# A change to a kernel

A Trainium2 kernel in raw Bass. Each change is traced through the code before it is run; then its result is given, and at the end why.

## The inputs

From the reference program:

~~~python
kernel_name = 'mk_lm_tower_d1_tok_ids256_r4_c5d1f5'
~~~

The reference program's inputs, by name, type and shape:

~~~text
x: int32 [2, 2048]
L0_tok_a_n: float32 [50257, 64]
L0_tok_b_n: float32 [50257, 64]
L0_tok_rule_transform: float32 [100, 64, 64]
L0_tok_token_rules: int32 [50257]
L0_tok_proj_w: float32 [64, 64]
L0_tok_proj_b: float32 [64]
L0_attn_key_matrices: float32 [8, 64, 64]
L0_attn_query_matrices: float32 [8, 64, 64]
L0_attn_value_in_matrices: float32 [8, 64, 64]
L0_attn_value_out_matrices: float32 [8, 64, 64]
L0_ffn_Wq_pk: float32 [64, 512]
L0_ffn_pk_keys: float32 [2, 64, 8, 32]
L0_ffn_Wq: float32 [64, 512]
L0_ffn_keys_table: float32 [32768, 64]
L0_ffn_values_table: float32 [32768, 64]
L0_ffn_Wo: float32 [512, 64]
~~~

## The kernel

This version passes the check below. Parts that the changes do not touch are left out, as marked.

~~~python
import math
from contextlib import ExitStack
import numpy as np
import concourse.bass as bass
from concourse import mybir
F32 = mybir.dt.float32
BF16 = mybir.dt.bfloat16
I32 = mybir.dt.int32
U32 = mybir.dt.uint32
ALU = mybir.AluOpType
ACT = mybir.ActivationFunctionType
AX = mybir.AxisListType.X
P = 128
BANK = 512
BLK = BANK // P
EPS = 1e-5
LOWEST = -3.0e38
TOPK = 16
RSQRT_SEED = 0x5F3759DF
ROUND = 1.5 * 2.0**23
def two_pi_parts():
    c1 = np.float32(6.28125)
    c2 = np.float32(np.floor((2 * math.pi - float(c1)) * 2.0**26) / 2.0**26)
    c3 = np.float32(2 * math.pi - float(c1) - float(c2))
    return float(c1), float(c2), float(c3)
def staircase():
    runs, at = [], 0
    for a in range(TOPK):
        n = TOPK // (a + 1)
        if runs and runs[-1][2] == n:
            runs[-1][1] += 1
        else:
            runs.append([a, 1, n, at])
        at += n
    return runs, at
def lm_block(nc, x, a_n, b_n, rule_transform, token_rules, proj_w, proj_b, key_m, query_m, vin_m,
             vout_m, wq_pk, pk_keys, wq, keys_table, values_table, wo, out):
    NB, S = x.shape
    T = S // P
    VOCAB, D = a_n.shape
    H = key_m.shape[0]
    PAIRS = H // 2
    NRULES = rule_transform.shape[0]
    RC = NRULES // 2
    MG = 5
    RG = RC // MG
    NKEYS = pk_keys.shape[1]
    ROWS = keys_table.shape[0]
    HROWS = ROWS // H
    NP = 2 * H
    RUNS, NC = staircase()
    SLOTS = 4
    EQH = 2
    LEAD = 3
    RING = LEAD + 1
    GT = 4
    CODE = 2 * ROWS
    assert CODE * NC < 2**24
    RS = RG // 5
    assert LEAD == 3 and T > 2 * LEAD
    assert H == 8 and RG == 5 * RS and H // EQH == 4
    assert D == 64 and NKEYS == D and NRULES % (2 * MG) == 0
    kv_table = nc.dram_tensor("kv_table", [ROWS, 2 * D], F32, kind="Internal").ap()
    plan = [("embed", 0), ("rows", 0)]
    rows_beside = lambda t: 0 < t and t + 1 < T
    def plan_front(t):
        if t < T:
            if (t + 1) % GT == 0 and t + 1 < T:
                plan.append(("embed", (t + 1) // GT))
            plan.append(("front", t))
    for t in range(LEAD):
        plan_front(t)
        plan.append(("choice", t))
        if t == 0:
            plan.append(("rows", 1))
    for t in range(T):
        if t:
            plan.append(("back", t - 1))
        plan_front(t + LEAD)
    plan.append(("back", T - 1))
    def choice_beside(att, t, head):
        if head % 2 == 0 and att == 2 and t + LEAD < T:
            return t + LEAD, head // 2
        if head % 2 == 0 and (att == 1 and t > LEAD or att == 2 and t == T - LEAD):
            return (t - 1 if att == 1 else T - 1), H // 2 + head // 2
    heads_at = {}
    for t in range(T):
        if t == 0:
            places = ([("front", 1, h) for h in (5, 7)] + [("front", 2, h) for h in (1, 2, 4, 6)] +
                      [("front", 3, h) for h in (1, 3)])
        elif t == 1:
            places = [("back", 0, h) for h in (0, 1, 3, 5)] + [("front", 4, h) for h in (1, 3, 5, 7)]
        elif t + LEAD < T:
            places = ([("back", t - 1, h) for h in (1, 3, 5, 7)] +
                      [("front", t + LEAD, h) for h in (1, 3, 5, 7)])
        elif t < T - 1:
            places = [("back", t - 1, h) for h in range(H)]
        else:
            places = [("back", t - 1, h) for h in (1, 3, 5, 7)] + [("back", t, h) for h in (3, 3, 5, 5)]
        for h in range(H):
            heads_at.setdefault(places[h], []).append((t, h))
    order = [(1 if what == "front" else 2, t) for what, t in plan if what in ("front", "back")]
    n_chunks = lambda t: (t + BLK) // BLK
    first_chunk, first_head, CHUNKS = {}, {}, 0
    for n, at in enumerate(order):
        first_chunk[at], first_head[at] = CHUNKS, n * H
        CHUNKS += H * n_chunks(at[1])
    with ExitStack() as ctx:
        def sb(name, shape, dt=F32):
            return ctx.enter_context(nc.sbuf_tensor(name, shape, dt))
        def sem(name):
            return ctx.enter_context(nc.semaphore(name))
# ... lines 113 to 126 left out
        A = sb("A", [P, NP * NKEYS])
        Wq = sb("Wq", [P, H * D])
        projT = sb("projT", [P, 2 * D])
        projb = sb("projb", [P, 1])
        ident = sb("ident", [P, P])
# ... lines 132 to 144 left out
        h1 = sb("h1", [P, RING, D])
        stats = sb("stats", [P, 6])
        meanvar = sb("meanvar", [P, 2])
        rs = sb("rs", [P, 4])
        xd = sb("xd", [P, 2, D])
        x2T = sb("x2T", [P, P])
        qT2 = sb("qT2", [P, RING, PAIRS, P])
        q1 = sb("q1", [P, H, P])
        q2 = sb("q2", [P, H, P])
        work = sb("work", [P, EQH * TOPK * NC])
# ... lines 155 to 165 left out
        G = sb("G", [P, SLOTS, TOPK, 2 * D])
# ... lines 167 to 175 left out
        bank = [ctx.enter_context(nc.psum_tensor(f"bank{i}", [P, BANK], F32)) for i in range(8)]
        SB, TB, VB, FB = bank[0:4], bank[4], bank[5:7], bank[7]
# ... lines 178 to 191 left out
        s_fT = sem("fourier_transposed"); s_fTs = sem("fourier_transposed_in_sbuf")
# ... lines 193 to 202 left out
        s_x2 = sem("x2_ready"); s_x2T = sem("x2_transposed"); s_x2Ts = sem("x2T_in_sbuf")
        s_sim = sem("pk_scores"); s_sims = sem("pk_scores_in_sbuf")
        s_q2 = sem("q2"); s_q2s = sem("q2_in_sbuf")
        s_fd = sem("final_less_max"); s_fe = sem("final_exp")
        s_row = sem("rows_chosen")
# ... lines 208 to 212 left out
        with nc.Block() as setup:
            @setup.sync
            def _(sp):
                def load(dst, src):
                    sp.dma_start(dst, src).then_inc(s_wload, 16)
# ... lines 218 to 235 left out
                def step(ins):
                    steps[0] += 1
                    ins.then_inc(s_pool, 1)
                    pool.wait_ge(s_pool, steps[0])
# ... lines 240 to 255 left out
            @setup.scalar
            def _(act):
                act.wait_ge(s_wload, 16 * 11)
                act.wait_ge(s_rules, 32)
                act.dma_start(kv_table[:, 0:D], keys_table).then_inc(s_table, 16)
                act.dma_start(kv_table[:, D:2 * D], values_table).then_inc(s_table, 16)
                act.wait_ge(s_wT, 1)
                act.wait_ge(s_zero, 1)
                for dst, src in ((KT, SB[0]), (QT, SB[1]), (VinT, SB[2])):
                    nc.scalar.copy(dst, src[0:D, :])
# ... lines 266 to 272 left out
                last.then_inc(s_wTs, 1)
                act.wait_ge(s_wP, 1)
                nc.scalar.copy(M1[0:D, :], SB[0][0:D, :])
                nc.scalar.copy(WX1[0:D, :, 0:D], SB[1][0:D, :].rearrange("p (n e) -> p n e", e=D))
# ... lines 277 to 279 left out
            @setup.tensor
            def _(pe):
                pe.wait_ge(s_wload, 16 * 11)
                pe.wait_ge(s_const, 1)
                i64 = ident[0:D, 0:D]
                for n in range(H):
# ... lines 286 to 289 left out
                for c in range(4):
                    nc.tensor.transpose(SB[3][:, c * D:(c + 1) * D], rawWpk[:, c * P:(c + 1) * P], i64)
                    nc.tensor.transpose(SB[3][:, 256 + c * D:256 + (c + 1) * D], rawPk[:, c * P:(c + 1) * P], i64)
                nc.tensor.transpose(TB[0:D, 0:D], rawProj[:, 0:D], i64).then_inc(s_wT, 1)
                pe.wait_ge(s_wTs, 1)
                for n in range(H):
                    c = slice(n * D, (n + 1) * D)
# ... lines 297 to 301 left out
                last.then_inc(s_wP, 1)
                pe.wait_ge(s_wPs, 1)
                pe.wait_ge(s_rules, 32)
            @setup.vector
            def _(dve):
                for zero in (M1[D:P, :], A[D:P, :], Wq[D:P, :], projT[D:P, :], fT[D:P, :], q1[:], q2[:], WX1[:], WX2[:]):
                    last = nc.vector.memset(zero, 0.0)
                last.then_inc(s_cleared, 1)
                dve.wait_ge(s_cleared, 1)
                nc.vector.memset(WX1[D:D + 1, :, D:D + 1], 1.0)
                nc.vector.memset(WX2[D:D + 1, :, D:D + 1], 1.0)
                nc.vector.memset(pkD, 0.0).then_inc(s_zero, 1)
                nc.vector.memset(x1[:, :, D:D + 1], 1.0)
                nc.vector.memset(v2[:, :, :, D:D + 1], 1.0)
        def batch(b):
            with nc.Block() as block:
                @block.sync
                def _(sp):
                    x_tiles = x.rearrange("b (t p) -> b p t", p=P)
                    out_tiles = out.rearrange("b (t p) e -> b t p e", p=P)
                    with nc.allow_non_contiguous_dma(reason="one id for each partition"):
                        sp.dma_start(ids[:], x_tiles[bass.ds(b, 1), :, :].rearrange("o p t -> p (o t)")).then_inc(s_ids, 16)
                    for t in range(T):
                        sp.wait_ge(s_h, order.index((2, t)) + 1)
                        sp.dma_start(out_tiles[bass.ds(b, 1), t, :, :].rearrange("o p e -> p (o e)"),
                                     obuf[:, t % 2, :]).then_inc(s_out[t % 2], 16)
                    for n in range(2):
                        sp.wait_ge(s_out[n], 16 * T // 2)
                @block.gpsimd
                def _(pool):
                    def embedding(g):
                        if g >= 2:
                            pool.wait_ge(s_fT, GT * (g - 1))
                        for j in range(GT):
                            t = g * GT + j
                            at = bass.IndirectOffsetOnAxis(ap=ids[:, t:t + 1].bitcast(U32), axis=0)
                            e = g % 2
                            pool.indirect_dma_start(e_a[:, e, j, :], None, a_n, at).then_inc(s_emb[e], 16)
                            pool.indirect_dma_start(e_b[:, e, j, :], None, b_n, at).then_inc(s_emb[e], 16)
                            pool.indirect_dma_start(rule_i[:, e, j:j + 1], None, token_rules.unsqueeze(1), at).then_inc(s_emb[e], 16)
                    pool.wait_ge(s_ids, 16)
                    embedding(0)
                    embedding(1)
                    pool.wait_ge(s_table, 32)
                    for t in range(T):
                        g = (t + LEAD + 1) // GT
                        if (t + LEAD + 1) % GT == 0 and 2 <= g < T // GT:
                            embedding(g)
                        pool.wait_ge(s_row, t + 1)
                        for h in range(H):
                            n = t * H + h
# ... lines 353 to 366 left out
                def _(act):
                    def attention(att, t):
                        g0, n0, n = first_chunk[att, t], first_head[att, t], n_chunks(t)
                        widths = [min(BLK, t + 1 - BLK * c) * P for c in range(n)]
                        total = H * n
                        def copy_probsT(k):
                            g, width = g0 + k, widths[k % n]
                            act.wait_ge(s_tr, g + 1)
                            if g >= 2:
                                act.wait_ge(s_pv, g - 1)
                            nc.scalar.copy(probsT[:, g % 2, 0:width], TB[:, 0:width]).then_inc(s_pt, 1)
                        def copy_zT(h):
                            act.wait_ge(s_pv, g0 + (h + 1) * n)
                            if n0 + h >= 2:
                                act.wait_ge(s_y, n0 + h - 1)
                            nc.scalar.copy(zT[:, h % 2, :], VB[h % 2][0:D + 1, 0:P]).then_inc(s_zTs, 1)
                        def new_keys(k):
                            if att == 2 and k < total and k % (2 * n) == 0:
                                copy_pair(t, k // (2 * n), g0 + k)
                        for k in range(min(4, total)):
                            new_keys(k)
                        for k in range(total + 2):
                            if n > 1 and 1 <= k <= total:
                                copy_probsT(k - 1)
                            if k < total:
                                h, c, g = k // n, k % n, g0 + k
                                if c == 0:
                                    beside(att, t, h)
                                    act.wait_ge(s_max, n0 + h + 1)
                                if g >= 4:
                                    act.wait_ge(s_tr, g - 3)
                                nc.scalar.activation(probs[:, g % 4, 0:widths[c]], SB[g % 4][:, 0:widths[c]], ACT.Exp,
                                                     bias=nmax[:, h:h + 1]).then_inc(s_exp, 1)
                            if n == 1 and 1 <= k <= total:
                                copy_probsT(k - 1)
                            new_keys(k + 4)
                            if k >= 2 and (k - 1) % n == 0:
                                copy_zT((k - 1) // n - 1)
                    def copy_pair(t, c, g):
                        act.wait_ge(s_comb, t * H + 2 * c + 2)
                        hs = slice(2 * c, 2 * c + 2)
                        nc.scalar.copy(k_rows[:, c * P:(c + 1) * P].rearrange("p (h f) -> p h f", f=D),
                                       kv[:, hs, 0:D]).then_inc(s_ks, 1)
                        nc.scalar.copy(v2[:, t, hs, 0:D], kv[:, hs, D:2 * D]).then_inc(s_vs, 1)
                        act.wait_ge(s_kT, t * PAIRS + c + 1)
                        nc.scalar.copy(k2T[:, c, t * P:(t + 1) * P], SB[g % 4][:, 0:P]).then_inc(s_kTs, 1)
                    def embed(g):
                        act.wait_ge(s_angle, g + 1)
                        nc.scalar.activation(trig[:, 2:4, :, :], trig[:, 2:4, :, :], ACT.Sin).then_inc(s_trig, 1)
                    def row_step(t, step):
                        done = t + 1
                        if step == 0:
                            act.wait_ge(s_fT, done)
                            nc.scalar.copy(fT[0:D, :], FB[0:D, 0:P]).then_inc(s_fTs, 1)
                        elif step == 1:
                            act.wait_ge(s_base, done)
                            if t:
                                act.wait_ge(s_mask, t * RG)
                            nc.scalar.activation(base2[:], FB[:, P:2 * P], ACT.Identity, bias=projb[:, 0:1])
                            nc.scalar.activation(rule_row[:], FB[:, 2 * P:3 * P], ACT.Identity,
                                                 bias=half[:, 0:1]).then_inc(s_bases, 1)
                        elif step == 7:
                            act.wait_ge(s_ruled, done * RG)
                            nc.scalar.copy(hT[:], FB[0:D, 0:P]).then_inc(s_hTs, 1)
                    def rows_end(t):
                        act.wait_ge(s_xT, t + 1)
                        nc.scalar.copy(x1T[:, t * P:(t + 1) * P], FB[:, 2 * P:3 * P]).then_inc(s_xTs, 1)
                    def choice_step(t, step):
                        if step == 4:
                            act.wait_ge(s_fd, t + 1)
                            w = weight[:, t % RING, :, :]
                            nc.scalar.activation(w, w, ACT.Exp).then_inc(s_fe, 1)
                    def beside(att, t, h):
                        if att == 1 and rows_beside(t):
                            row_step(t + 1, h)
                        if att == 2 and h == 7 and t + LEAD < T:
                            choice_step(t + LEAD, 4)
                    def front(t):
                        done = t + 1
                        act.wait_ge(s_q1, done)
                        for r in range(2):
                            rows = slice(r * D, (r + 1) * D)
                            last = nc.scalar.copy(q1[rows, r:H:2, :], FB[rows, :].rearrange("p (c q) -> p c q", q=P))
                        last.then_inc(s_q1s, 1)
                        attention(1, t)
                        if rows_beside(t):
                            rows_end(t + 1)
                        act.wait_ge(s_x2T, done)
                        nc.scalar.copy(x2T[:], FB[:, 0:P]).then_inc(s_x2Ts, 1)
                        act.wait_ge(s_sim, done)
                        if t:
                            act.wait_ge(s_row, t)
                        for n in range(2):
                            last = nc.scalar.copy(work[:, n * BANK:(n + 1) * BANK], SB[n][:, :])
                        last.then_inc(s_sims, 1)
                        act.wait_ge(s_q2, done)
                        nc.scalar.mul(qT2[:, t % RING, :, :], FB[:, :].rearrange("p (c q) -> p c q", q=P),
                                      float(D) ** -0.5).then_inc(s_q2s, 1)
                    def back(t):
                        act.wait_ge(s_q2s, t + 1)
                        for r in range(2):
                            rows = slice(r * D, (r + 1) * D)
                            last = nc.scalar.copy(q2[rows, r:H:2, :], qT2[rows, t % RING, :, :])
                        last.then_inc(s_q2p, 1)
                        attention(2, t)
                    for what, t in plan:
                        if what == "embed":
                            embed(t)
                        elif what == "rows":
                            for step in range(H):
                                row_step(t, step)
                            rows_end(t)
                        elif what == "choice":
                            for step in range(H):
                                choice_step(t, step)
                        elif what == "front":
                            front(t)
                        elif what == "back":
                            back(t)
                @block.tensor
                def _(pe):
                    def attention(att, t):
                        g0, n0, n = first_chunk[att, t], first_head[att, t], n_chunks(t)
                        blocks = [min(BLK, t + 1 - BLK * c) for c in range(n)]
                        total = H * n
                        def scores(k):
                            h, c, g = k // n, k % n, g0 + k
                            if g >= 4:
                                pe.wait_ge(s_exp, g - 3)
                            if att == 2 and k % (2 * n) == 0:
                                pair = h // 2
                                pe.wait_ge(s_ks, t * PAIRS + pair + 1)
                                nc.tensor.transpose(SB[g % 4][:, 0:P], k_rows[:, pair * P:(pair + 1) * P],
                                                    ident[:]).then_inc(s_kT, 1)
                                pe.wait_ge(s_vs, t * PAIRS + pair + 1)
                                pe.wait_ge(s_kTs, t * PAIRS + pair + 1)
                            keys = slice(c * BANK, c * BANK + blocks[c] * P)
                            q = (q1 if att == 1 else q2)[:, h, :]
                            k_all = x1T[:, keys] if att == 1 else k2T[:, h // 2, keys]
                            diagonal = c == n - 1
                            last = nc.tensor.matmul(SB[g % 4][:, 0:blocks[c] * P], q, k_all, start=True, stop=not diagonal)
                            if diagonal:
                                last = nc.tensor.matmul(SB[g % 4][:, (blocks[c] - 1) * P:blocks[c] * P], ident_bf[:],
                                                        mask[:], start=False, stop=True)
                            last.then_inc(s_qk, 1)
                        def transposes(k):
                            g = g0 + k
                            pe.wait_ge(s_exp, g + 1)
                            if g >= 1:
                                pe.wait_ge(s_pt, g)
                            for j in range(blocks[k % n]):
                                last = nc.tensor.transpose(TB[:, j * P:(j + 1) * P],
                                                           probs[:, g % 4, j * P:(j + 1) * P], ident[:])
                            last.then_inc(s_tr, 1)
                        def weigh_values(k):
                            h, c, g = k // n, k % n, g0 + k
                            pe.wait_ge(s_pt, g + 1)
                            if c == 0 and n0 + h >= 2:
                                pe.wait_ge(s_acc, n0 + h - 1)
                            for j in range(blocks[c]):
                                at = c * BLK + j
                                v = x1[:, at, :] if att == 1 else v2[:, at, h, :]
                                last = nc.tensor.matmul(VB[h % 2][0:D + 1, 0:P], v, probsT[:, g % 2, j * P:(j + 1) * P],
                                                        start=at == 0, stop=at == t)
                            last.then_inc(s_pv, 1)
                        def project(h):
                            pe.wait_ge(s_zTs, n0 + h + 1)
                            nc.tensor.matmul(VB[h % 2][:, 0:D + 1], zT[:, h % 2, :], (WX1 if att == 1 else WX2)[:, h, :],
                                             start=True, stop=True).then_inc(s_y, 1)
                        for k in range(min(4, total)):
                            scores(k)
                        for k in range(total + 2):
                            values_first = n > 1 and k % n == 0
                            if values_first and k:
                                weigh_values(k - 1)
                            if k < total:
                                if k % n == 0 and att == 1 and rows_beside(t):
                                    row_step(t + 1, k // n)
                                transposes(k)
                            if k + 4 < total:
                                scores(k + 4)
                            if 1 <= k <= total and not values_first:
                                weigh_values(k - 1)
                            if k >= 2 and (k - 1) % n == 0:
                                project((k - 1) // n - 1)
                        pe.wait_ge(s_h, order.index((att, t)) + 1)
                    def row_step(t, step):
                        done = t + 1
                        if step == 0:
                            if t % GT == 0:
                                pe.wait_ge(s_four, t // GT + 1)
                            nc.tensor.transpose(FB[0:D, 0:P], e_a[:, t // GT % 2, t % GT, :], ident[:]).then_inc(s_fT, 1)
                        elif step == 1:
                            pe.wait_ge(s_fTs, done)
                            nc.tensor.matmul(FB[:, P:2 * P], projT[:], fT[:], start=True, stop=True)
                            nc.tensor.matmul(FB[:, 2 * P:3 * P], rule_of[:, t:t + 1].to_broadcast([P, P]), ident[:],
                                             start=True, stop=True).then_inc(s_base, 1)
                        elif step < 7:
                            for g in range((step - 2) * RS, (step - 1) * RS):
                                pe.wait_ge(s_mask, t * RG + g + 1)
                                for j in range(MG):
                                    c = g * MG + j
                                    last = nc.tensor.matmul(FB[0:D, 0:P], rules[:, c, :], masked[:, g % 2, j, :],
                                                            start=c == 0, stop=c == RC - 1)
                                last.then_inc(s_ruled, 1)
                        elif step == 7:
                            pe.wait_ge(s_hTs, done)
                            nc.tensor.transpose(FB[:, P:P + D], hT[:], ident[0:D, 0:D]).then_inc(s_h0, 1)
                    def rows_end(t):
                        pe.wait_ge(s_xd, t + 1)
                        nc.tensor.transpose(FB[:, 2 * P:3 * P], xd[:].rearrange("p r f -> p (r f)"), ident[:]).then_inc(s_xT, 1)
                        pe.wait_ge(s_xTs, t + 1)
                    def front(t):
                        done = t + 1
                        for c in range(PAIRS):
                            last = nc.tensor.matmul(FB[:, c * P:(c + 1) * P], M1[:, c * P:(c + 1) * P],
                                                    x1T[:, t * P:(t + 1) * P], start=True, stop=True)
                        last.then_inc(s_q1, 1)
                        pe.wait_ge(s_q1s, done)
                        attention(1, t)
                        if rows_beside(t):
                            rows_end(t + 1)
                        pe.wait_ge(s_x2, done)
                        nc.tensor.transpose(FB[:, 0:P], xd[:].rearrange("p r f -> p (r f)"), ident[:]).then_inc(s_x2T, 1)
                        pe.wait_ge(s_x2Ts, done)
                        for n in range(2):
                            last = nc.tensor.matmul(SB[n][:, :], x2T[:], A[:, n * BANK:(n + 1) * BANK], start=True, stop=True)
                        last.then_inc(s_sim, 1)
                        for c in range(PAIRS):
                            last = nc.tensor.matmul(FB[:, c * P:(c + 1) * P], Wq[:, c * P:(c + 1) * P], x2T[:],
                                                    start=True, stop=True)
                        last.then_inc(s_q2, 1)
                        pe.wait_ge(s_sims, done)
                        pe.wait_ge(s_q2s, done)
                    def back(t):
                        pe.wait_ge(s_q2p, t + 1)
                        attention(2, t)
                    for what, t in plan:
                        if what == "rows":
                            for step in range(H):
                                row_step(t, step)
                            rows_end(t)
                        elif what == "front":
                            front(t)
                        elif what == "back":
                            back(t)
                @block.vector
                def _(dve):
                    steps = [0]
                    def link(ins):
                        steps[0] += 1
                        ins.then_inc(s_dve, 1)
                        dve.wait_ge(s_dve, steps[0])
                    V = nc.vector
                    def divide_ids():
# ... lines 622 to 624 left out
                        hi, lo = float(VOCAB // 256 * 256), float(VOCAB % 256)
                        dve.wait_ge(s_ids, 16)
                        link(V.tensor_copy(f, ids[:]))
                        link(V.tensor_scalar(r0, f, inv, None, ALU.mult))
# ... lines 629 to 636 left out
                    def embed(g):
# ... lines 638 to 646 left out
                        link(V.scalar_tensor_tensor(cs, sn, -1.0, sn, ALU.mult, ALU.max))
                        V.tensor_scalar(cs, cs, -1.0, math.pi / 2, ALU.mult, ALU.add).then_inc(s_angle, 1)
                        dve.wait_ge(s_trig, g + 1)
                        dve.wait_ge(s_emb[g % 2], 16 * 3 * GT * (g // 2 + 1))
                        a, bb = e_a[:, g % 2, :, :], e_b[:, g % 2, :, :]
                        V.tensor_tensor(a, a, cs, ALU.mult)
                        link(V.tensor_tensor(bb, bb, sn, ALU.mult))
                        V.tensor_copy(rule_of[:, g * GT:(g + 1) * GT], rule_i[:, g % 2, :])
                        V.tensor_tensor(a, a, bb, ALU.add).then_inc(s_four, 1)
                    def layernorm_scale(src):
                        v, y, u = rs[:, 0:1], rs[:, 1:2], rs[:, 2:3]
                        link(V.bn_stats(stats[:], src))
                        link(V.bn_aggr(meanvar[:], stats[:]))
                        link(V.tensor_scalar(v, meanvar[:, 1:2], EPS, None, ALU.add))
                        link(V.tensor_scalar(u.bitcast(I32), v.bitcast(I32), 1, None, ALU.logical_shift_right))
                        link(V.tensor_scalar(y.bitcast(I32), u.bitcast(I32), -1.0, float(RSQRT_SEED), ALU.mult, ALU.add))
                        for _ in range(3):
                            link(V.tensor_scalar(u, y, y, v, ALU.mult, ALU.mult))
                            link(V.tensor_scalar(u, u, -0.5, 1.5, ALU.mult, ALU.add))
                            link(V.tensor_tensor(y, y, u, ALU.mult))
                    def combine_at(stage, tile, place):
                        for t, h in heads_at.get((stage, tile, place), ()):
                            n = t * H + h
                            slot = n % SLOTS
                            uses = len(range(slot, T * H, SLOTS))
                            if t:
                                dve.wait_ge(s_ks, (t - 1) * PAIRS + h // 2 + 1)
                                dve.wait_ge(s_vs, (t - 1) * PAIRS + h // 2 + 1)
                            dve.wait_ge(s_g[slot], 256 * (n // SLOTS + 1))
                            w = weight[:, t % RING, h, :].unsqueeze(2).to_broadcast([P, TOPK, 2 * D])
                            rows = G[:, slot, :, :]
                            link(V.tensor_tensor(rows, rows, w, ALU.mult))
                            last = V.tensor_reduce(kv[:, h, :], rows.rearrange("p r f -> p f r"), AX, ALU.add)
                            last.then_inc(s_comb, 1)
                    def attention(att, t):
                        g0, n0, n = first_chunk[att, t], first_head[att, t], n_chunks(t)
                        widths = [min(BLK, t + 1 - BLK * c) * P for c in range(n)]
                        before, total = (h0[:], h1[:, t % RING, :]) if att == 1 else (h1[:, t % RING, :], obuf[:, t % 2, :])
                        def add(h):
                            dve.wait_ge(s_y, n0 + h + 1)
                            y = VB[h % 2]
                            link(V.reciprocal(rec[:, h % 2:h % 2 + 1], y[:, D:D + 1]))
                            last = V.scalar_tensor_tensor(total, y[:, 0:D], rec[:, h % 2:h % 2 + 1],
                                                          total if h else before, ALU.mult, ALU.add)
                            last.then_inc(s_acc, 1)
                            dve.wait_ge(s_acc, n0 + h + 1)
                        for h in range(H + 2):
                            if h < H:
                                for c in range(n):
                                    g = g0 + h * n + c
                                    dve.wait_ge(s_qk, g + 1)
                                    dst = nmax[:, h:h + 1] if n == 1 else mx[:, h % 2, c:c + 1]
                                    last = V.tensor_reduce(dst, SB[g % 4][:, 0:widths[c]], AX, ALU.max, negate=n == 1)
                                if n > 1:
                                    link(last)
                                    last = V.tensor_reduce(nmax[:, h:h + 1], mx[:, h % 2, 0:n], AX, ALU.max, negate=True)
                                last.then_inc(s_max, 1)
                            if att == 1 and rows_beside(t) and h <= H:
                                row_step(t + 1, h)
                            if h < H and choice_beside(att, t, h):
                                choice_step(*choice_beside(att, t, h))
                            combine_at("front" if att == 1 else "back", t, h)
                            if h >= 2:
                                add(h - 2)
                        nc.vector.sem_inc(s_h, 1)
                    def top8(values, largest, index, rank, n):
                        ranks = slice(rank, rank + 8)
                        for j in range(n):
                            last = V.max(largest[:, j, ranks], values[:, j, :])
                        link(last)
                        for j in range(n):
                            last = V.max_index(index[:, j, ranks], largest[:, j, ranks], values[:, j, :])
                        if rank + 8 < TOPK:
                            for j in range(n):
                                last = V.match_replace(values[:, j, :], largest[:, j, ranks], values[:, j, :], LOWEST)
                        link(last)
                    def row_step(t, step):
                        done = t + 1
                        if 1 <= step < 6:
                            dve.wait_ge(s_bases, done)
                            for g in range((step - 1) * RS, step * RS):
                                if t * RG + g >= 2:
                                    dve.wait_ge(s_ruled, t * RG + g - 1)
                                for j in range(MG):
                                    last = V.scalar_tensor_tensor(masked[:, g % 2, j, :], rule_row[:],
                                                                  2.0 * (g * MG + j), base2[:], ALU.is_equal, ALU.mult)
                                last.then_inc(s_mask, 1)
                        elif step == 8:
                            dve.wait_ge(s_h0, done)
                            link(V.tensor_copy(h0[:], FB[:, P:P + D]))
                            layernorm_scale(h0[:])
                            V.tensor_scalar(xd[:], h0[:].unsqueeze(1).to_broadcast([P, 2, D]), meanvar[:, 0:1],
                                            rs[:, 1:2], ALU.subtract, ALU.mult)
                            V.tensor_scalar(x1[:, t, 0:D], h0[:], meanvar[:, 0:1], rs[:, 1:2],
                                            ALU.subtract, ALU.mult).then_inc(s_xd, 1)
                    def front(t):
                        attention(1, t)
                        h = h1[:, t % RING, :]
                        layernorm_scale(h)
                        if rows_beside(t):
                            dve.wait_ge(s_xT, t + 2)
                        V.tensor_scalar(xd[:], h.unsqueeze(1).to_broadcast([P, 2, D]), meanvar[:, 0:1], rs[:, 1:2],
                                        ALU.subtract, ALU.mult).then_inc(s_x2, 1)
                    def choice_step(t, step):
                        done = t + 1
                        w = weight[:, t % RING, :, :]
                        if step == 0:
                            dve.wait_ge(s_sims, done)
                            top8(scores_pk, sv, si, 0, NP)
                        elif step == 1:
                            top8(scores_pk, sv, si, 8, NP)
                            s0, s1, i0, i1 = sv[:, 0:H, :], sv[:, H:NP, :], si[:, 0:H, :], si[:, H:NP, :]
                            link(V.scalar_tensor_tensor(jrow[:], i1, float(NKEYS), head_row[:], ALU.mult, ALU.add))
                            for a, rows, n, at in RUNS:
                                for dst, left, right in ((cand, s0, s1), (cand_row, i0, jrow)):
                                    if rows == 1:
                                        o, l, r = (dst[:, :, at:at + n], left[:, :, a:a + 1].to_broadcast([P, H, n]),
                                                   right[:, :, 0:n])
                                    else:
                                        shape = [P, H, rows, n]
                                        o = dst[:, :, at:at + rows * n].rearrange("p h (a b) -> p h a b", b=n)
                                        l = left[:, :, a:a + rows].unsqueeze(3).to_broadcast(shape)
                                        r = right[:, :, 0:n].unsqueeze(2).to_broadcast(shape)
                                    last = V.tensor_tensor(o, l, r, ALU.add)
                            link(last)
                            link(V.tensor_tensor(cand_row[:], cand_row[:], place[:].unsqueeze(1).to_broadcast([P, H, NC]),
                                                 ALU.add))
                        elif step == 2:
                            top8(cand, fv, fpos, 0, H)
                        elif step == 3:
                            top8(cand, fv, fpos, 8, H)
                            V.tensor_tensor(w, fv[:], fv[:, :, 0:1].to_broadcast([P, H, TOPK]), ALU.subtract).then_inc(s_fd, 1)
                            link(V.tensor_scalar(fcode[:], fpos[:], float(CODE), None, ALU.mult))
                        else:
                            hs = slice((step - 4) * EQH, (step - 3) * EQH)
                            far = work[:].rearrange("p (h r c) -> p h r c", h=EQH, c=NC)
                            shape = [P, EQH, TOPK, NC]
                            link(V.tensor_tensor(far, cand_row[:, hs, :].unsqueeze(2).to_broadcast(shape),
                                                 fcode[:, hs, :].unsqueeze(3).to_broadcast(shape), ALU.subtract))
                            link(V.tensor_reduce(fcode[:, hs, :], far, AX, ALU.min, apply_absolute_value=True))
                        if step == 7:
                            dve.wait_ge(s_fe, done)
                            link(V.tensor_reduce(wsum[:], w, AX, ALU.add))
                            link(V.reciprocal(wsum[:], wsum[:]))
                            link(V.tensor_tensor(w, w, wsum[:].unsqueeze(2).to_broadcast([P, H, TOPK]), ALU.mult))
                            V.tensor_copy(row_u[:, t % RING, :], fcode[:].rearrange("p h r -> p (h r)")).then_inc(s_row, 1)
                    def back(t):
                        if t >= 2:
                            dve.wait_ge(s_out[t % 2], 16 * (t // 2))
                        attention(2, t)
                    divide_ids()
                    for what, t in plan:
                        if what == "embed":
                            embed(t)
                        elif what == "rows":
                            for step in range(H + 1):
                                row_step(t, step)
                        elif what == "choice":
                            for step in range(H):
                                choice_step(t, step)
                        elif what == "front":
                            front(t)
                        elif what == "back":
                            back(t)
        with nc.Fori(0, NB) as b:
            batch(b)
            nc.all_engine_barrier(sems_to_clear=batch_sems)
_INS = ["x", "L0_tok_a_n", "L0_tok_b_n", "L0_tok_rule_transform", "L0_tok_token_rules", "L0_tok_proj_w",
        "L0_tok_proj_b", "L0_attn_key_matrices", "L0_attn_query_matrices", "L0_attn_value_in_matrices",
        "L0_attn_value_out_matrices", "L0_ffn_Wq_pk", "L0_ffn_pk_keys", "L0_ffn_Wq", "L0_ffn_keys_table",
        "L0_ffn_values_table", "L0_ffn_Wo"]
def kernel(**inputs):
    import numpy as _np
# ... lines 820 to 824 left out
    for name in _INS:
        a = _np.ascontiguousarray(inputs[name])
        arrays[f"in_{name}"] = a
        args.append(nc.dram_tensor(f"in_{name}", a.shape, _mybir.dt.from_np(a.dtype), kind="ExternalInput").ap())
    b, s = inputs["x"].shape
    out = nc.dram_tensor("out_rows", (b, s, inputs["L0_tok_a_n"].shape[1]), _mybir.dt.float32, kind="ExternalOutput").ap()
# ... lines 831 to 834 left out
~~~

## The check

Each version is built for the chip and then run in the instruction-level simulator with its race detector on. The run must end, and the outputs must be finite and agree with the reference within bounds. A version can fail by a data race, a semaphore race, a deadlock, NaN or inf, wrong values, a read of memory that it has not written, or a refusal by the build. The simulator fills memory that was never written with NaN and refuses most reads of bytes that still belong to an earlier tile.

## Change 1, to the kernel above

~~~diff
--- before.py
+++ after.py
@@ -70,6 +70,7 @@
             plan.append(("front", t))
     for t in range(LEAD):
         plan_front(t)
+        plan.append(("queries", t))
         plan.append(("choice", t))
         if t == 0:
             plan.append(("rows", 1))
@@ -78,9 +79,10 @@
             plan.append(("back", t - 1))
         plan_front(t + LEAD)
     plan.append(("back", T - 1))
+    queries_beside = lambda att, t, head: att == 2 and t + LEAD < T and head < 5
     def choice_beside(att, t, head):
-        if head % 2 == 0 and att == 2 and t + LEAD < T:
-            return t + LEAD, head // 2
+        if head >= 4 and att == 2 and t + LEAD < T:
+            return t + LEAD, head - 4
         if head % 2 == 0 and (att == 1 and t > LEAD or att == 2 and t == T - LEAD):
             return (t - 1 if att == 1 else T - 1), H // 2 + head // 2
     heads_at = {}
@@ -91,7 +93,7 @@
         elif t == 1:
             places = [("back", 0, h) for h in (0, 1, 3, 5)] + [("front", 4, h) for h in (1, 3, 5, 7)]
         elif t + LEAD < T:
-            places = ([("back", t - 1, h) for h in (1, 3, 5, 7)] +
+            places = ([("back", t - 1, h) for h in (1, 2, 3, 5)] +
                       [("front", t + LEAD, h) for h in (1, 3, 5, 7)])
         elif t < T - 1:
             places = [("back", t - 1, h) for h in range(H)]
@@ -439,8 +441,10 @@
                     def beside(att, t, h):
                         if att == 1 and rows_beside(t):
                             row_step(t + 1, h)
-                        if att == 2 and h == 7 and t + LEAD < T:
-                            choice_step(t + LEAD, 4)
+                        if queries_beside(att, t, h):
+                            query_step(t + LEAD, h)
+                        if h == 1 and choice_beside(att, t, 0) and choice_beside(att, t, 0)[1] == 4:
+                            choice_step(choice_beside(att, t, 0)[0], 4)
                     def front(t):
                         done = t + 1
                         act.wait_ge(s_q1, done)
@@ -451,17 +455,20 @@
                         attention(1, t)
                         if rows_beside(t):
                             rows_end(t + 1)
-                        act.wait_ge(s_x2T, done)
-                        nc.scalar.copy(x2T[:], FB[:, 0:P]).then_inc(s_x2Ts, 1)
-                        act.wait_ge(s_sim, done)
-                        if t:
-                            act.wait_ge(s_row, t)
-                        for n in range(2):
-                            last = nc.scalar.copy(work[:, n * BANK:(n + 1) * BANK], SB[n][:, :])
-                        last.then_inc(s_sims, 1)
-                        act.wait_ge(s_q2, done)
-                        nc.scalar.mul(qT2[:, t % RING, :, :], FB[:, :].rearrange("p (c q) -> p c q", q=P),
-                                      float(D) ** -0.5).then_inc(s_q2s, 1)
+                    def query_step(t, step):
+                        if step == 1:
+                            act.wait_ge(s_x2T, t + 1)
+                            nc.scalar.copy(x2T[:], FB[:, 0:P]).then_inc(s_x2Ts, 1)
+                        elif step in (2, 3):
+                            part = step - 2
+                            act.wait_ge(s_sim, 2 * t + part + 1)
+                            if t:
+                                act.wait_ge(s_row, t)
+                            nc.scalar.copy(work[:, part * BANK:(part + 1) * BANK], FB[:, :]).then_inc(s_sims, 1)
+                        elif step == 4:
+                            act.wait_ge(s_q2, t + 1)
+                            nc.scalar.mul(qT2[:, t % RING, :, :], FB[:, :].rearrange("p (c q) -> p c q", q=P),
+                                          float(D) ** -0.5).then_inc(s_q2s, 1)
                     def back(t):
                         act.wait_ge(s_q2s, t + 1)
                         for r in range(2):
@@ -479,6 +486,9 @@
                         elif what == "choice":
                             for step in range(H):
                                 choice_step(t, step)
+                        elif what == "queries":
+                            for step in range(5):
+                                query_step(t, step)
                         elif what == "front":
                             front(t)
                         elif what == "back":
@@ -542,6 +552,8 @@
                             if k < total:
                                 if k % n == 0 and att == 1 and rows_beside(t):
                                     row_step(t + 1, k // n)
+                                if k % n == 0 and queries_beside(att, t, k // n):
+                                    query_step(t + LEAD, k // n)
                                 transposes(k)
                             if k + 4 < total:
                                 scores(k + 4)
@@ -578,6 +590,8 @@
                         pe.wait_ge(s_xTs, t + 1)
                     def front(t):
                         done = t + 1
+                        if t:
+                            pe.wait_ge(s_q2s, t)
                         for c in range(PAIRS):
                             last = nc.tensor.matmul(FB[:, c * P:(c + 1) * P], M1[:, c * P:(c + 1) * P],
                                                     x1T[:, t * P:(t + 1) * P], start=True, stop=True)
@@ -586,18 +600,24 @@
                         attention(1, t)
                         if rows_beside(t):
                             rows_end(t + 1)
-                        pe.wait_ge(s_x2, done)
-                        nc.tensor.transpose(FB[:, 0:P], xd[:].rearrange("p r f -> p (r f)"), ident[:]).then_inc(s_x2T, 1)
-                        pe.wait_ge(s_x2Ts, done)
-                        for n in range(2):
-                            last = nc.tensor.matmul(SB[n][:, :], x2T[:], A[:, n * BANK:(n + 1) * BANK], start=True, stop=True)
-                        last.then_inc(s_sim, 1)
-                        for c in range(PAIRS):
-                            last = nc.tensor.matmul(FB[:, c * P:(c + 1) * P], Wq[:, c * P:(c + 1) * P], x2T[:],
-                                                    start=True, stop=True)
-                        last.then_inc(s_q2, 1)
-                        pe.wait_ge(s_sims, done)
-                        pe.wait_ge(s_q2s, done)
+                    def query_step(t, step):
+                        if step == 1:
+                            pe.wait_ge(s_x2, t + 1)
+                            nc.tensor.transpose(FB[:, 0:P], xd[:].rearrange("p r f -> p (r f)"), ident[:]).then_inc(s_x2T, 1)
+                        elif step in (2, 3):
+                            part = step - 2
+                            if part == 0:
+                                pe.wait_ge(s_x2Ts, t + 1)
+                            else:
+                                pe.wait_ge(s_sims, 2 * t + 1)
+                            nc.tensor.matmul(FB[:, :], x2T[:], A[:, part * BANK:(part + 1) * BANK],
+                                             start=True, stop=True).then_inc(s_sim, 1)
+                        elif step == 4:
+                            pe.wait_ge(s_sims, 2 * t + 2)
+                            for c in range(PAIRS):
+                                last = nc.tensor.matmul(FB[:, c * P:(c + 1) * P], Wq[:, c * P:(c + 1) * P], x2T[:],
+                                                        start=True, stop=True)
+                            last.then_inc(s_q2, 1)
                     def back(t):
                         pe.wait_ge(s_q2p, t + 1)
                         attention(2, t)
@@ -606,6 +626,9 @@
                             for step in range(H):
                                 row_step(t, step)
                             rows_end(t)
+                        elif what == "queries":
+                            for step in range(5):
+                                query_step(t, step)
                         elif what == "front":
                             front(t)
                         elif what == "back":
@@ -701,13 +724,15 @@
                                     link(last)
                                     last = V.tensor_reduce(nmax[:, h:h + 1], mx[:, h % 2, 0:n], AX, ALU.max, negate=True)
                                 last.then_inc(s_max, 1)
+                            if h >= 2:
+                                add(h - 2)
                             if att == 1 and rows_beside(t) and h <= H:
                                 row_step(t + 1, h)
+                            if queries_beside(att, t, h):
+                                query_step(t + LEAD, h)
                             if h < H and choice_beside(att, t, h):
                                 choice_step(*choice_beside(att, t, h))
                             combine_at("front" if att == 1 else "back", t, h)
-                            if h >= 2:
-                                add(h - 2)
                         nc.vector.sem_inc(s_h, 1)
                     def top8(values, largest, index, rank, n):
                         ranks = slice(rank, rank + 8)
@@ -741,17 +766,19 @@
                                             ALU.subtract, ALU.mult).then_inc(s_xd, 1)
                     def front(t):
                         attention(1, t)
-                        h = h1[:, t % RING, :]
-                        layernorm_scale(h)
-                        if rows_beside(t):
-                            dve.wait_ge(s_xT, t + 2)
-                        V.tensor_scalar(xd[:], h.unsqueeze(1).to_broadcast([P, 2, D]), meanvar[:, 0:1], rs[:, 1:2],
-                                        ALU.subtract, ALU.mult).then_inc(s_x2, 1)
+                    def query_step(t, step):
+                        if step == 0:
+                            h = h1[:, t % RING, :]
+                            layernorm_scale(h)
+                            if rows_beside(t):
+                                dve.wait_ge(s_xT, t + 2)
+                            V.tensor_scalar(xd[:], h.unsqueeze(1).to_broadcast([P, 2, D]), meanvar[:, 0:1], rs[:, 1:2],
+                                            ALU.subtract, ALU.mult).then_inc(s_x2, 1)
                     def choice_step(t, step):
                         done = t + 1
                         w = weight[:, t % RING, :, :]
                         if step == 0:
-                            dve.wait_ge(s_sims, done)
+                            dve.wait_ge(s_sims, 2 * done)
                             top8(scores_pk, sv, si, 0, NP)
                         elif step == 1:
                             top8(scores_pk, sv, si, 8, NP)
@@ -804,6 +831,9 @@
                         elif what == "choice":
                             for step in range(H):
                                 choice_step(t, step)
+                        elif what == "queries":
+                            for step in range(5):
+                                query_step(t, step)
                         elif what == "front":
                             front(t)
                         elif what == "back":
~~~

### Trace

1. The diff, in order.
- Plan: `("queries", t)` is placed between `front` and `choice` for t = 0, 1, 2.
- `queries_beside`: att 2, t + 3 < T, heads 0 to 4. `choice_beside`: steps 0 to 3 of tile t+3 move from heads 0, 2, 4, 6 to heads 4 to 7.
- `heads_at`: places in back(t-1) become 1, 2, 3, 5. This touches `kv`, `G`, s_comb.
- Scalar `beside`: query steps are added, and the Exp on `weight` moves to head 1 of the attention that runs choice step 4.
- Scalar `query_step`: x2T, `work` (from FB instead of SB[0] and SB[1]), qT2; s_x2Ts, s_sims twice per tile, s_q2s.
- Tensor: `query_step` on FB; s_x2T, s_sim twice per tile, s_q2. `front` gains `pe.wait_ge(s_q2s, t)` for t > 0 and loses its tail.
- Vector: `add(h - 2)` moves earlier, the layernorm becomes query step 0, and choice step 0 waits for s_sims at 2 * done.

2. Plan by hand: embed 0, rows 0, front 0, queries 0, choice 0, rows 1, front 1, queries 1, choice 1, front 2, queries 2, choice 2, embed 1, front 3, back 0, front 4, back 1, front 5, and so on. Queries 3 run inside back 0 and queries 4 inside back 1. With t + 3 < T the last are queries T-1, in back T-4, after front T-1. Each tile gets its queries once, after its front.

3. Choice order. For tile 3, steps 0 to 3 run at heads 4 to 7 of back 0 and steps 4 to 7 at heads 0, 2, 4, 6 of front 4. Vector step 3 raises s_fd to 4 at head 7 of back 0. ScalarE waits for it at head 1 of front 4, and vector step 7 waits for s_fe at head 6. Tile T-1 gets its second half in back T-3: `choice_beside(2, T-3, 0)` returns step 4, so the Exp runs there too. The chain is acyclic.

4. Waits removed from the tensor `front`: s_x2, s_x2Ts, s_sims and s_q2s, all for `done`. The first three reappear in `query_step`. The last, `pe.wait_ge(s_q2s, done)`, stood after the Wq matmuls and kept TensorE off FB until ScalarE had read it. Its replacement is `if t: pe.wait_ge(s_q2s, t)` at the head of `front`. Does every FB writer after query step 4 pass through that line?

5. Queries 1: the next TensorE entry is front 2 (choice is nothing on TensorE), which waits for s_q2s >= 2. Queries 2: front 3 waits for 3. Queries 3 in back 0: the rest of attention 2 writes SB, TB and VB, then front 4 waits for 4. Those are ordered. For the last, queries T-1 in back T-4, only backs follow, and with `rows_beside` limited to att 1 no later FB writer appears in the batch.

6. Queries 0: the next TensorE entry is rows 1, not front 1. TensorE's stream is:
 - `pe.wait_ge(s_sims, 2)`, then four matmuls into `FB[:, c * P:(c + 1) * P]`, the last raising s_q2 to 1;
 - choice 0: the tensor plan loop has no branch for it;
 - row_step(1, 0): `if t % GT == 0` is 1 % 4, false, so there is no s_four wait; then `nc.tensor.transpose(FB[0:D, 0:P], e_a[:, t // GT % 2, t % GT, :], ident[:])`.
 Nothing waits between the Wq matmuls and this transpose.

7. On ScalarE, query_step(0, 4) does `act.wait_ge(s_q2, 1)` and then reads all of `FB[:, :]` into qT2 slot 0, raising s_q2s to 1. The transpose writes partitions 0 to 63, columns 0 to 127 of that bank. Can another semaphore order the pair? TensorE's last wait before the transpose is s_sims >= 2, met by ScalarE's copy at step 3, which comes before the read in question. `s_q2s` is first awaited by TensorE in front 1, after rows 1. The later row_step(1, 1) wait on s_fTs is behind the transpose. So no edge runs from the ScalarE read to the TensorE write.

8. Could the timing keep it harmless? TensorE issues the transpose directly behind the matmul whose completion releases ScalarE. The accesses share bytes and a bank, and the Trainium skill's PSUM page says that two engines on one bank and quadrant at the same time raise a collision that the hardware does not arbitrate. The bytes for head pair 0 of qT2 could also be overwritten by e_a transposed. A race detector needs only the missing edge, and it is missing on every schedule.

9. Remaining FB hand-over: query step 2 writes all of FB after s_x2Ts, so x2T's read is complete. Step 3 waits for s_sims 2t+1, and step 4 waits for 2t+2. Each copy out precedes the next overwrite. In back 0, query step 1 follows front 3's `pe.wait_ge(s_xTs, ...)`, so row data is already out.

10. `work`: ScalarE writes it for tile 4 in back 1 after s_row >= 4, which follows choice 3's step 7 in front 4; the `far` use is over. `xd`: query step 0 for tile 3 waits for s_xT >= 5, so the transpose of tile 4's rows is done. The next write, row_step(5, 8) in front 4, comes after the vector wait for s_sims >= 8 in back 0, which follows the xd transpose.

11. Deadlock in back 0, n = 1: vector head 0 gives s_x2 = 4; TensorE head 1 transposes; ScalarE head 1 copies x2T; TensorE heads 2 and 3 make the two halves; ScalarE copies them at heads 2 and 3; vector waits for both at head 4, after `add(2)`. That add needs project(2), which TensorE issues at k = 4, after query step 4. Step 4 waits for the ScalarE copy of head 3, which does not need vector head 4. No cycle arises.

12. Moved combines: tile 2's head 2 now sits at head 3 of back 1 and waits for s_ks and s_vs of pair 1 of tile 1, which ScalarE copies before its main loop (k = 2 for n = 1). For n = 2 it is copied in iteration 0. The weight ring slot of tile t is rewritten by choice t+4 in back t+1, after front t+3 holds the last combine. These hold.

13. Weighing: the moved accesses in the steady state are ordered, and no cycle was found. One certain fault remains, at the first batch's rows 1: the TensorE transpose into FB against the ScalarE scaling read of FB for queries 0. It is reached early and does not depend on schedule. Wrong values in qT2 would be a later consequence. The forecast is a data race on PSUM bank 7.

Verdict before the run: it fails with a data race (chance of passing: 4 in 100).

### Result

The version failed with a data race.

~~~text
PsumBankConflict: PSUM bank conflict (core 0): Activation READ(bank7) and the earlier PE WRITE(bank7) both use PSUM bank 7, partitions 0-31, and nothing orders them: the earlier instruction is PE instruction #160 and engine Activation is only synchronized with PE instructions through #159.
Prior Instruction I-11944 :  PE Matmult out=[dt.float32@bank7_set:[[512, 64], [1, 128]]] in=[dt.float32@ident_set:[[128, 128], [1, 128]], dt.float32@e_a_set+64:[[512, 128], [1, 64]]] start_tensor_calc=True stop_tensor_calc=True is_transpose=True tile_size=(128, 64) tile_position=(0, 0)  update:S[fourier_transposed]++1
Current Instruction I-6870 : ACT Activation wait:S[q2]>=1 out=[dt.float32@qT2_set:[[2048, 128], [1, 512]]] in=[dt.float32@bank7_set:[[512, 128], [1, 512]], 0, 0.125, 0] func=ActivationFunctionType.Identity  update:S[q2_in_sbuf]++1
~~~

## Trying a fix

Steps 6 and 7 found it: the PE write is `row_step(1, 0)`'s transpose into bank7, updating `fourier_transposed`; the Activation read is `query_step(0, 4)`'s scaling by 0.125, waiting for `q2`. PE #160 follows the last PE instruction, #159, that Activation knows. TensorE needs `s_q2s` before leaving the queries entry.

~~~diff
--- before.py
+++ after.py
@@ -630,4 +630,5 @@
                             for step in range(5):
                                 query_step(t, step)
+                            pe.wait_ge(s_q2s, t + 1)
                         elif what == "front":
                             front(t)
~~~

The wait puts ScalarE's read of FB before the transpose of rows 1. It sits in the plan's TensorE branch, so it covers queries 0 to 2; the wait in `front` covers those inside backs that still have a front after them. ScalarE reaches the scaling without anything later from TensorE, so no cycle arises. The remaining risk is a fault in the moved steps of the backs that the early stop hid. Chance of passing: 83 in 100.

The patched version passed the check.

The pass confirms that the missing edge was the reported fault and that no further fault was hidden from this check; the patched version was not run on a chip. The patch cures it: ScalarE's read now precedes any later `FB` write. After queries 1 and 2 the wait repeats what fronts 2 and 3 already ask. It gives up no part of the change. A wait at the end of tensor `query_step` step 4 would also order the pair, but would make TensorE wait inside backs too; that form was not run.

## Why change 1 failed

The deciding rule is in the message: a write and a read by two engines in the same PSUM bank and 32-partition quadrant need an order between them. Before the change, `pe.wait_ge(s_q2s, done)` at the end of the tensor `front` supplied it, whichever plan entry came next. A chip is exposed too: the Trainium skill's PSUM page says that colliding readers mostly get wrong data. How often it strikes is not run.

The trace in hindsight. The forecast was right, and by the real cause. Steps 4, 6 and 7 decided it, and they hold. The patched version has the same moved queries, combines and adds, so its pass supports the closures in steps 9 to 12 in the simulator; it says nothing of a chip. Step 13's wrong `qT2` values are not run, since the checker stopped first.

To carry over. When a closing wait on a shared PSUM bank moves from the end of one stage to the start of the next, list in plan order every later access that the waiting engine makes to the same quadrants of that bank. Check that each of them, one-off entries such as the start-up `("rows", 1)` included, comes after the moved wait or after another wait that gives the same order.
